# SBUF placement of the Pool pause scratch: the scoped memory overlays of the FFN and attention phases

A Trainium2 kernel in raw Bass, reviewed for correctness before it was run.

## The reference

~~~python
import numpy as np
import jax
import jax.numpy as jnp
def _softmax(x, axis=-1):
    return jax.nn.softmax(x, axis=axis)
def _gelu(x):
    return jax.nn.gelu(x, approximate=True)
def _silu(x):
    return jax.nn.silu(x)
def _sigmoid(x):
    return jax.nn.sigmoid(x)
def _layernorm(x, axis=-1, eps=1e-05):
    m = jnp.mean(x, axis=axis, keepdims=True)
    v = jnp.var(x, axis=axis, keepdims=True)
    return (x - m) / jnp.sqrt(v + eps)
def _scatter_add(tgt, idx, src, axis=0):
    return tgt.at[idx].add(src)
def _segment_sum(src, seg, n):
    return jax.ops.segment_sum(src, seg, n)
kernel_name = 'mk_macaron_d1_jaxref_r8_bceeae'
def setup_inputs(seed: int=0):
    np.random.seed(seed)
    _w = jnp.asarray
    def _L0_attn_setup():
        import jax, jax.numpy as jnp
        import numpy as np
        B, S, E, H = (2, 256, 128, 16)
        D = E // H
        key = jax.random.key(seed)
        ks = jax.random.split(key, 5)
        return {'hidden_states': jax.random.normal(ks[0], (B, S, E), dtype=jnp.float32), 'c_attn_w': jax.random.normal(ks[1], (E, 3 * E), dtype=jnp.float32) * 0.02, 'c_attn_b': jax.random.normal(ks[2], (3 * E,), dtype=jnp.float32) * 0.02, 'c_proj_w': jax.random.normal(ks[3], (E, E), dtype=jnp.float32) * 0.02, 'c_proj_b': jax.random.normal(ks[4], (E,), dtype=jnp.float32) * 0.02}
    _L0_attn_in = _L0_attn_setup()
    def _L0_ffn_setup():
        import jax, jax.numpy as jnp
        import numpy as np
        H, I, E_ROUTED, TOP_K = (128, 352, 7, 2)
        B, S = (4, 256)
        def _expert(h, g, u, d):
            return jnp.einsum('...i,hi->...h', jax.nn.silu(h @ g.T) * (h @ u.T), d)
        key = jax.random.key(seed)
        ks = jax.random.split(key, 10)
        sc = 0.02
        return {'x': jax.random.normal(ks[0], (B, S, H), dtype=jnp.float32), 'sg': jax.random.normal(ks[1], (I, H), dtype=jnp.float32) * sc, 'su': jax.random.normal(ks[2], (I, H), dtype=jnp.float32) * sc, 'sd': jax.random.normal(ks[3], (H, I), dtype=jnp.float32) * sc, 'rg': jax.random.normal(ks[4], (E_ROUTED, I, H), dtype=jnp.float32) * sc, 'ru': jax.random.normal(ks[5], (E_ROUTED, I, H), dtype=jnp.float32) * sc, 'rd': jax.random.normal(ks[6], (E_ROUTED, H, I), dtype=jnp.float32) * sc, 'wr': jax.random.normal(ks[7], (E_ROUTED, H), dtype=jnp.float32) * sc, 'rb': jnp.zeros((E_ROUTED,), dtype=jnp.float32)}
    _L0_ffn_in = _L0_ffn_setup()
    _d = {'L0_attn_hidden_states': _L0_attn_in['hidden_states'], 'L0_attn_c_attn_w': _L0_attn_in['c_attn_w'], 'L0_attn_c_attn_b': _L0_attn_in['c_attn_b'], 'L0_attn_c_proj_w': _L0_attn_in['c_proj_w'], 'L0_attn_c_proj_b': _L0_attn_in['c_proj_b'], 'L0_ffn_sg': _L0_ffn_in['sg'], 'L0_ffn_su': _L0_ffn_in['su'], 'L0_ffn_sd': _L0_ffn_in['sd'], 'L0_ffn_rg': _L0_ffn_in['rg'], 'L0_ffn_ru': _L0_ffn_in['ru'], 'L0_ffn_rd': _L0_ffn_in['rd'], 'L0_ffn_wr': _L0_ffn_in['wr'], 'L0_ffn_rb': _L0_ffn_in['rb']}
    _x0 = _d['L0_attn_hidden_states']
    _d['L0_attn_hidden_states'] = jax.random.normal(jax.random.fold_in(jax.random.key(seed), 1), (2, 1024, 128), dtype=_x0.dtype)
    del _x0
    return _d
def reference(L0_attn_hidden_states, L0_attn_c_attn_w, L0_attn_c_attn_b, L0_attn_c_proj_w, L0_attn_c_proj_b, L0_ffn_sg, L0_ffn_su, L0_ffn_sd, L0_ffn_rg, L0_ffn_ru, L0_ffn_rd, L0_ffn_wr, L0_ffn_rb):
    def _L0_attn_ref(hidden_states, c_attn_w, c_attn_b, c_proj_w, c_proj_b):
        import jax, jax.numpy as jnp
        import numpy as np
        B, S, E, H = (2, 256, 128, 16)
        D = E // H
        x = hidden_states
        b, s, _ = x.shape
        w_q, w_k, w_v = jnp.split(c_attn_w, 3, axis=1)
        q_b, k_b, v_b = jnp.split(c_attn_b, 3, axis=0)
        v = x @ w_v + v_b
        v = v.reshape(b, s, H, D).transpose(0, 2, 1, 3)
        q = (x @ w_q + q_b) @ w_k.T + k_b
        qh = q.reshape(b, s, H, D).transpose(0, 2, 1, 3)
        kh = x.reshape(b, s, H, D).transpose(0, 2, 1, 3)
        scale = 1.0 / jnp.float32(D) ** 0.5
        scores = jnp.einsum('bhqd,bhkd->bhqk', qh.astype(jnp.float32), kh.astype(jnp.float32)) * scale
        causal = jnp.tril(jnp.ones((s, s), dtype=bool))
        mask_value = jnp.finfo(jnp.float32).min
        scores = jnp.where(causal[None, None], scores, mask_value)
        probs = jax.nn.softmax(scores, axis=-1).astype(v.dtype)
        out = jnp.einsum('bhqk,bhkd->bhqd', probs, v)
        out = out.transpose(0, 2, 1, 3).reshape(b, s, E)
        out = out @ c_proj_w + c_proj_b
        return out
    def _L0_ffn_ref(x, sg, su, sd, rg, ru, rd, wr, rb):
        import jax, jax.numpy as jnp
        import numpy as np
        H, I, E_ROUTED, TOP_K = (128, 352, 7, 2)
        B, S = (4, 256)
        def _expert(h, g, u, d):
            return jnp.einsum('...i,hi->...h', jax.nn.silu(h @ g.T) * (h @ u.T), d)
        shared_out = _expert(x, sg, su, sd)
        logits = x @ wr.T + rb
        probs = jax.nn.softmax(logits, axis=-1)
        scores, idx = jax.lax.top_k(probs, TOP_K)
        scores = scores / scores.sum(axis=-1, keepdims=True)
        w = jnp.sum(scores[..., None] * jax.nn.one_hot(idx, E_ROUTED, dtype=x.dtype), axis=-2)
        out = shared_out
        for e in range(E_ROUTED):
            out = out + w[..., e:e + 1] * _expert(x, rg[e], ru[e], rd[e])
        return out
    x = L0_attn_hidden_states
    x = x + 0.5 * _L0_ffn_ref(_layernorm(x, axis=-1), L0_ffn_sg, L0_ffn_su, L0_ffn_sd, L0_ffn_rg, L0_ffn_ru, L0_ffn_rd, L0_ffn_wr, L0_ffn_rb)
    x = x + _L0_attn_ref(_layernorm(x, axis=-1), L0_attn_c_attn_w, L0_attn_c_attn_b, L0_attn_c_proj_w, L0_attn_c_proj_b)
    x = x + 0.5 * _L0_ffn_ref(_layernorm(x, axis=-1), L0_ffn_sg, L0_ffn_su, L0_ffn_sd, L0_ffn_rg, L0_ffn_ru, L0_ffn_rd, L0_ffn_wr, L0_ffn_rb)
    return x
_drawn_inputs = setup_inputs
def setup_inputs(seed=0):
    import zlib
    import numpy as np
    out = dict(_drawn_inputs(seed))
    spreads = {'L0_ffn_rb': (0.0, 0.8)}
    factors = {'L0_attn_c_attn_w': 8.0,
     'L0_attn_c_attn_b': 8.0,
     'L0_attn_c_proj_w': 8.0,
     'L0_attn_c_proj_b': 2.77,
     'L0_ffn_sg': 5.527,
     'L0_ffn_su': 5.253,
     'L0_ffn_sd': 5.278,
     'L0_ffn_rg': 8.0,
     'L0_ffn_ru': 8.0,
     'L0_ffn_rd': 8.0,
     'L0_ffn_wr': 8.0}
    for name, (base, spread) in spreads.items():
        noise = np.random.default_rng([zlib.crc32(name.encode()), seed]).standard_normal(out[name].shape)
        drawn = base * np.exp(spread * noise) if base else spread * noise
        out[name] = jnp.asarray(drawn.astype(out[name].dtype))
    for name, factor in factors.items():
        out[name] = (out[name] * factor).astype(out[name].dtype)
    return out
~~~

## The kernel before

This version failed with a data race:

~~~text
RaceCondition: Single-core race (core 0)
READ(keys1) without proper synchronization with prior op WRITE(m_rows) which is DVE instruction #502, but this READ is only synchronized with DVE instructions through #501.
Prior Instruction I-12773 : DVE TensorCopy wait:S[a_ring]>=41 out=[dt.float32r@m_rows_set+4096:[[128, 32], [1, 128]]] in=[dt.float32@psum_set+512:[[4096, 32], [1, 128]]]  update:S[a_taken]++1
Current Instruction I-4212 :  PE Matmult wait:S[a_taken]>=40 out=[dt.float32@psum_set:[[4096, 128], [1, 256]]] in=[dt.float32r@keys1_set:[[4096, 128], [1, 256]], dt.float32r@queries1_set+128:[[1024, 128], [1, 128]]] start_tensor_calc=True stop_tensor_calc=True tile_size=(128, 128) tile_position=(0, 0) 
~~~

Parts that the change does not touch are left out, as marked.

~~~python
from contextlib import ExitStack
import numpy as np
import concourse.bass as bass
from concourse import mybir
F32 = mybir.dt.float32
F32R = mybir.dt.float32r
BF16 = mybir.dt.bfloat16
ALU = mybir.AluOpType
ACT = mybir.ActivationFunctionType
AX = mybir.AxisListType
P = 128
BATCH, SEQ, EMB = 2, 1024, 128
HEADS, HDIM = 16, 8
TOKENS = BATCH * SEQ
TT = TOKENS // P
CHUNK = 512
NCH = TOKENS // CHUNK
TPC = CHUNK // P
HID, ROUTED = 352, 7
EXPERTS = ROUTED + 1
LN_EPS = 1e-5
SCALE = 1.0 / float(np.sqrt(HDIM))
MASKED = -1e30
GROUPS = BATCH * HEADS // 4
GPB = GROUPS // BATCH
KT = SEQ // P
NGATE = 8
def at(start, n):
    return slice(start, start + n) if isinstance(start, int) else bass.ds(start, n)
HT = [(0, P), (P, P), (2 * P, HID - 2 * P)]
GH, GL, UH, UL, DN = 0, HID, 2 * HID, 3 * HID, 4 * HID
WCOLS = 4 * HID + 3 * 2 * EMB
ACOLS = 3 * P
NJ = (2 * TOKENS + ROUTED * (P - 1)) // P
SPAN = 2 * TT
SPARES = TOKENS + NJ * P
HALF = TT // 2
PARTS = [(0, HALF), (HALF, TT)]
WHOLE = -(-(SEQ * 2 - ROUTED * (P - 1)) // P)
LISTS = [(0, WHOLE), (WHOLE, NJ - WHOLE)]
REGION = TOKENS + P
EXTRA = NJ - 2 * TOKENS // P
SORTED = ROUTED * REGION + EXTRA * P
BATCHES = [(0, 2)] + [(j, 4) for j in range(2, NJ, 4)]
assert sum(n for _, n in BATCHES) == NJ and WHOLE in [j for j, _ in BATCHES]
BATCH_OF = [b for b, (_, n) in enumerate(BATCHES) for _ in range(n)]
BEFORE = (13, 14)
JOBS = [[("s", t) for t in range(b)] + [("r", j) for j in range(NJ)] + [("s", t) for t in range(b, TT)]
        for b in BEFORE]
NQ = NJ + TT
def shared_done(f, c):
    order = [t for kind, t in JOBS[f] if kind == "s"]
    return max(n for n, t in enumerate(order) if t // TPC == c) + 1
def n_bank(k, c):
    return LATE_N_BANK[c] if k == 2 else N_BANKS[c % 2]
ONE_AT = (13, 16)
def at_bank(f, q):
    return AT_BANKS[q % 2 if q >= ONE_AT[f] else 0]
def batch_at(f, step):
    for b, (j, _) in enumerate(BATCHES):
        if step == BEFORE[f] + j - min(b, 2):
            return b
    return None
RING_Y = 8
ROW = EMB + 2
ID, CODE = EMB, EMB + 1
def ring_count(f, ring, j):
    return 16 * (f * len(range(j % ring, NJ, ring)) + j // ring + 1)
MAX_BANKS = [
    [(0, 0, 1, 0, True), (2, 0, 3, 1, True)],
    [(1, 0, 2, 0, True), (5, 4, 2, 2, True)],
    [(5, 0, 4, 0, False)],
    [(4, 0, 4, 0, False)],
    [(4, 4, 1, 0, True), (6, 4, 3, 1, True)],
    [(6, 0, 4, 0, False)],
    [(3, 0, 4, 0, True)],
    [(7, 0, 4, 0, False)],
    [(7, 4, 4, 0, True)],
]
NBANK = len(MAX_BANKS)
NMAX = 4 * NBANK
def max_slots():
    runs = {}
    for b, pieces in enumerate(MAX_BANKS):
        for i, _, n, at0, _ in pieces:
            lo, hi = runs.get(i, (99, 0))
            runs[i] = (min(lo, 4 * b + at0), max(hi, 4 * b + at0 + n))
    assert all(hi - lo == i + 1 for i, (lo, hi) in runs.items())
    return runs
UNITS = [(kt, half, tuple(range(j, j + per)))
         for kt in range(KT) for half in range(2) if kt < 4 * (half + 1)
         for per in [min(4, CHUNK // (CHUNK * (half + 1) - max(kt * P, CHUNK * half)))]
         for per in [(1, 1, 2, 2, 4)[per]]
         for j in range(0, 4, per)]
NU = len(UNITS)
FIRST_UNIT = [min(n for n, (kt, _, _) in enumerate(UNITS) if kt == k) for k in range(KT)] + [NU]
DIAGONAL_UNITS = [sum(1 for kt, half, _ in UNITS if kt == k and half == k // 4) for k in range(KT)]
LEAD = NMAX // 3
MT_LATER = 3
def ring_of_body(nxt, nxt2):
    a = [("max", 1, n) for n in range(LEAD, NMAX)] if nxt else []
    b = [("max", 2, n) for n in range(LEAD)] if nxt2 else []
    ring = a[:4] + [("out", -1, 1)] + a[4:] + b[:MT_LATER]
    if nxt:
        ring += [("mrow", 1, 0), ("mrow", 1, 1)]
    ring += b[MT_LATER:]
    ring.insert(min(len(ring), 34), ("out", 0, 0))
    return ring
RING_PROLOGUE = [("max", 0, n) for n in range(NMAX)] + [("max", 1, n) for n in range(MT_LATER)] + \
                [("mrow", 0, 0), ("mrow", 0, 1)] + [("max", 1, n) for n in range(MT_LATER, LEAD)]
LOOPED = GROUPS - 2
LOOP3 = LOOPED // 3
LOOP, LAST_BUT_ONE, LAST = 0, 1, 2
RINGS = [ring_of_body(True, True), ring_of_body(True, False), ring_of_body(False, False)]
ORDERS = [["URURURbURURURaURUR", "URURbURURaRURUR", "URURbURUaRURR", "URURbURaRUR", "URURaRURU", "URUaRR", "URaR",
           "URURaURURUURUU"],
          ["UURURbURURaURURUR", "URURbURURaRURUR", "URURbURUaRURR", "URURbURaRUR", "UUaRUUR", "UUa", "UaR",
           "UUaUUUUUU"],
          ["UURUEbEUUaUUUE", "UUbUEUaUU", "UUbUUaEU", "UUEbUaUE", "UUaUUE", "UaU", "URa", "aE"]]
RINGN = len(RINGS[LOOP])
RING0 = [len(RING_PROLOGUE), len(RING_PROLOGUE), len(RING_PROLOGUE) + len(RINGS[LAST_BUT_ONE]) - RINGN]
RING_END = RING0[LAST] + RINGN * (GROUPS - 1) + len(RINGS[LAST])
def count(p, u, each, more):
    return p * (3 * each) + (u * each + more)
def loads(p, u, d):
    return p + ((u + d) // 3 + 1)
G_BANK, U_BANK, Y_BANK, Z_BANK, R_BANK = (0, 1), (2, 3), 4, 6, 7
AT_BANKS = (5, 7)
N_BANKS = (5, 4)
RING, SLOTS, O_BANK = (0, 1, 2), (3, 4, 5), (6, 7)
TP_GROUPS = [(w, x) for x in range(EXPERTS) for w in ("g", "u", "d")]
NTP = len(TP_GROUPS)
TP_FIRST = 11
TP_BANK = [(0, 1, 2, 3, Z_BANK)[m % 5] if m < TP_FIRST else Z_BANK for m in range(NTP)]
RING_LAST = RING0[LAST] + RINGN * (GROUPS - 1)
EARLY_BANKS = [RING[((GROUPS - 1) % 3 * RINGN + RING0[LAST] + k) % 3] for k in range(3)]
PT_BANK = [EARLY_BANKS[1], EARLY_BANKS[2], 6, 7]
PM_BANK = [EARLY_BANKS[0], EARLY_BANKS[1], 6, 7]
LATE_N_BANK = [EARLY_BANKS[2], EARLY_BANKS[1], 6, 7]
R_BANKS = [[R_BANK, R_BANK], [EARLY_BANKS[0], R_BANK]]
TP_FREE = [max((p + 1 for p in range(m) if TP_BANK[p] == TP_BANK[m]), default=0) for m in range(NTP)]
N_CONST = 6
N_CONST2 = 7
N_SPARES = 4
N_GIVEN = 6
N_NAT = 13
N_SMALL, N_BIAS = 3, 5
N_CONST_DMA = 3
class Chip:
    pass
def place_memory(K, ctx):
    def sem(name):
        return ctx.enter_context(K.nc.semaphore(name))
    def sb(name, shape, dt=F32, scope=ctx):
        return scope.enter_context(K.nc.sbuf_tensor(name, shape, dt))
    K.z_dram = [K.nc.dram_tensor(f"z_rows{f}", (SORTED, ROW), F32, kind="Internal").ap() for f in range(2)]
    K.y_dram = [K.nc.dram_tensor(f"y_rows{f}", (SPARES + 2 * TOKENS, EMB), F32, kind="Internal").ap() for f in range(2)]
    K.q_dram = K.nc.dram_tensor("q_stack", (GROUPS * 4, 32, SEQ), F32, kind="Internal").ap()
    K.k_dram = K.nc.dram_tensor("k_stack", (GROUPS * 4, 32, SEQ), F32, kind="Internal").ap()
    K.out_tiles = K.result.rearrange("b (t p) e -> p (b t) e", p=P)
    K.x = sb("x", [P, TT, EMB])
    K.wall = sb("wall", [P, EXPERTS * WCOLS], F32R)
    K.small = {}
    for w in ("q", "k", "v", "p"):
        for part in ("h", "l"):
            K.small[w + part] = sb(f"w{w}_{part}", [P, EMB], F32R)
    K.rw = sb("rw", [P, 2 * NGATE], F32R)
    K.ident = sb("ident", [P, P])
    K.ident_b = sb("ident_b", [P, P], BF16)
    K.mask_b = sb("mask_b", [P, P], BF16)
    K.b_q = sb("b_q", [P, 1])
    K.b_k = sb("b_k", [P, 1])
    K.b_v = sb("b_v", [P, EMB])
    K.b_p = sb("b_p", [P, EMB])
    K.rb_row = sb("rb_row", [P, NGATE])
    K.rank = sb("rank", [P, NGATE])
    K.rank_i = sb("rank_i", [P, NGATE], mybir.dt.int32)
    K.lane_i = sb("lane_i", [P, 1], mybir.dt.int32)
    K.lane = sb("lane", [P, 1])
    K.stats = sb("stats", [P, 2, TPC, 6])
    K.mv = sb("mv", [P, 2, TPC, 2])
    K.var_e = sb("var_e", [P, 2, TPC])
    K.half_neg = sb("half_neg", [P, TPC])
    K.rstd = sb("rstd", [P, 2, TPC])
    K.m_neg = sb("m_neg", [P, 2, TPC])
    K.mr_neg = sb("mr_neg", [P, 2, TPC])
    K.z0 = sb("z0", [P, TPC, EMB])
    K.before_b = sb("before_b", [P, P], BF16)
    K.ones_b = sb("ones_b", [P, P], BF16)
    K.tile0 = sb("tile0", [P, NJ])
    K.ids = sb("ids", [P, TT])
    K.again = sb("again", [P, NGATE, TT])
    K.zero = sb("zero", [P, ROW])
    K.idle = sb("idle", [P, PAUSE], BF16)
    K.w = sb("w", [P, 2, TT])
    K.region = sb("region", [P, NGATE])
    K.spare = sb("spare", [P, NJ])
    K.rows_at = sb("rows_at", [P, NJ], mybir.dt.int32)
    K.d_run = sb("d_run", [P, NGATE * TT])
    K.d_cnt = sb("d_cnt", [P, N_CNT, NGATE])
    K.d_used = sb("d_used", [P, 1 + NGATE])
    K.pad_at = sb("pad_at", [P, ROUTED], mybir.dt.int32)
    K.to_row = sb("to_row", [P, NJ], mybir.dt.int32)
    K.slots = sb("slots", [P, SPAN], mybir.dt.int32)
    K.e_row = sb("e_row", [P, NJ])
    K.id_row = sb("id_row", [P, NJ])
    K.w_at = sb("w_at", [P, NJ], mybir.dt.int32)
    with ExitStack() as s:
        zt = [sb(f"zt_{part}", [P, TOKENS], F32R, scope=s) for part in ("h", "l")]
        with ExitStack() as s2:
            K.zrow = [sb("zrow", [P, TT, ROW], scope=s2), None]
            K.silu = sb("silu", [P, 2, HID], scope=s2)
            K.act = sb("act", [P, 2, ACOLS], scope=s2)
            K.at_h = sb("at_h", [P, 2, ACOLS], F32R, scope=s2)
            K.at_l = sb("at_l", [P, 2, ACOLS], F32R, scope=s2)
            with ExitStack() as s3:
                K.yc = sb("yc", [P, 2, 2, TPC, EMB], scope=s3)
            K.zg = sb("zg", [P, NJ, ROW], scope=s2)
            K.zs_h = sb("zs_h", [P, 2, CHUNK], F32R, scope=s2)
            K.zs_l = sb("zs_l", [P, 2, CHUNK], F32R, scope=s2)
            z1 = sb("z1", [P, TPC, EMB], scope=s2)
            K.ys = sb("ys", [P, RING_Y, EMB], scope=s2)
            K.nat_route = sb("nat_route", [P, P], scope=s2)
            K.col_i = sb("col_i", [P, 2 * NJ + TT], mybir.dt.int32, scope=s2)
            K.region_i = sb("region_i", [P, NGATE], mybir.dt.int32, scope=s2)
            with ExitStack() as s3:
                K.nat = {w: sb(f"nat_{w}", [P, EXPERTS, 3, EMB], scope=s3) for w in ("g", "u")}
                K.nat["d"] = sb("nat_d", [P, EXPERTS * HID + 32], scope=s3)
                K.nat_attn = sb("nat_attn", [P, 3 * EMB], scope=s3)
                K.nat_proj = sb("nat_proj", [P, EMB], scope=s3)
                rows = sb("rows", [32, 2, CHUNK], scope=s3)
                K.rows0, K.rows1 = rows[:, 0, :], rows[:, 1, :]
            with ExitStack() as s3:
                K.keys = [None, sb("keys1", [P, 4, SEQ], F32R, scope=s3), None]
                with ExitStack() as s4:
                    K.keys[0] = sb("keys0", [P, 4, SEQ], F32R, scope=s4)
                    K.keys[2] = sb("keys2", [P, 4, SEQ], F32R, scope=s4)
                with ExitStack() as s4:
                    zt_late = [sb(f"zt_late_{part}", [P, TOKENS], F32R, scope=s4) for part in ("h", "l")]
                    K.zt_h, K.zt_l = ([zt[part], zt[part], zt_late[part]] for part in range(2))
                    K.ao_f = sb("ao_f", [P, 2, CHUNK], scope=s4)
                    K.ao_h = sb("ao_h", [P, 2, CHUNK], F32R, scope=s4)
                    K.ao_l = sb("ao_l", [P, 2, CHUNK], F32R, scope=s4)
                    K.r_log = sb("r_log", [P, TT, NGATE], scope=s4)
                    K.r_exp = sb("r_exp", [P, TT, NGATE], scope=s4)
                    K.r_c = sb("r_c", [P, TT, NGATE], scope=s4)
                    K.r_w = sb("r_w", [P, TT, NGATE], scope=s4)
                    K.r_m = sb("r_m", [P, TT], scope=s4)
                    K.r_p2 = sb("r_p2", [P, TT], scope=s4)
                    K.r_sel = sb("r_sel", [P, 2 * TT * NGATE], BF16, scope=s4)
                    K.d_pos = sb("d_pos", [P, NGATE * TT], scope=s4)
                    K.d_slot = sb("d_slot", [P, TT], scope=s4)
                    K.d_end = sb("d_end", [P, LISTS[1][1], ROUTED], scope=s4)
                    K.d_raw = sb("d_raw", [P, 2, LISTS[1][1]], scope=s4)
        with ExitStack() as s2:
            K.q1_f = sb("q1_f", [P, 2, CHUNK], scope=s2)
            K.q1_h = sb("q1_h", [P, 2, CHUNK], F32R, scope=s2)
            K.q1_l = sb("q1_l", [P, 2, CHUNK], F32R, scope=s2)
            K.q_f = sb("q_f", [P, 2, CHUNK], scope=s2)
            K.q_h = sb("q_h", [P, 2, CHUNK], F32R, scope=s2)
            K.q_l = sb("q_l", [P, 2, CHUNK], F32R, scope=s2)
    with ExitStack() as s:
        K.zrow[1] = sb("zrow_late", [P, TT, ROW], scope=s)
    zrows = [[rows[:, c * TPC:(c + 1) * TPC, 0:EMB] for c in range(NCH)] for rows in K.zrow]
    K.z = [zrows[0], [K.z0[:, :, :], z1[:, :, :]] * 2, zrows[1]]
    with ExitStack() as s:
        K.o_all = sb("o_all", [P, GROUPS + 1, KT, 32], scope=s)
        K.probs = sb("probs", [P, 2, 4, SEQ], scope=s)
        K.vg = sb("vg", [P, KT, 4, 32], scope=s)
        K.queries = [sb(f"queries{u}", [P, SEQ], F32R, scope=s) for u in range(3)]
        K.v_all = sb("v_all", [P, GROUPS, KT, 32], scope=s)
        K.ot = sb("ot", [P, 2, CHUNK], scope=s)
        K.rsum = sb("rsum", [P, 16, 1], scope=s)
        K.mxp = sb("mxp", [P, 4, 4 * NBANK], scope=s)
        K.nmax = sb("nmax", [P, 4, KT], scope=s)
        K.mm_hl = sb("mm_hl", [P, 4, 2, KT], F32R, scope=s)
        K.m_rows = sb("m_rows", [64, P], F32R, scope=s)
    K.psum = ctx.enter_context(K.nc.psum_tensor("psum", [P, 8, CHUNK], F32))
    K.ld = {n: sem(f"ld_{n}") for n in ("nat", "nat2", "small", "bias", "const", "out")}
    K.ld_x = [sem(f"ld_x{b}") for b in range(BATCH)]
    K.passed = sem("passed")
    K.consts = sem("consts")
    K.tp_pe, K.tp_hi, K.tp_lo = sem("tp_pe"), sem("tp_hi"), sem("tp_lo")
    K.sw_hi, K.sw_lo = sem("sw_hi"), sem("sw_lo")
    K.padded, K.blank, K.cleared, K.padded0 = sem("padded"), sem("blank"), sem("cleared"), sem("act_padded")
    K.NS = [{n: sem(f"n{k}_{n}") for n in
                  ("bn", "mv", "rstd", "z", "tr", "hi", "lo")} for k in range(3)]
    K.RS = {n: sem(f"r_{n}") for n in ROUTE_STEPS}
    K.FF = [{n: sem(f"f{k}_{n}") for n in
                 ("up", "silu", "act", "tr", "hi", "lo", "down", "yev", "xs", "ids", "zt", "zhi", "zlo", "mix")} for k in range(2)]
    K.z_sc = [sem(f"z_sc{h}") for h in range(2)]
    K.spares, K.given = sem("spares"), sem("given")
    K.numbered, K.rows_known = sem("numbered"), sem("rows_known")
    K.blank_rows = [sem(f"blank_rows{f}") for f in range(2)]
    K.z_ld = [sem(f"z_ld{b}") for b in range(len(BATCHES))]
    K.y_st = [sem(f"y_st{v}") for v in range(RING_Y)]
    K.y_ld = [sem(f"y_ld{c}") for c in range(NCH)]
    K.consts2 = sem("consts2")
    K.rested, K.rests = sem("rested"), 0
    K.A = {n: sem(f"a_{n}") for n in
            ("q1", "q1f", "q1h", "q1l", "q", "qf", "qh", "ql", "v", "vev", "init",
             "ring", "taken", "mm", "sp", "ex", "mk", "pv", "oev", "vg", "ready", "nm", "rs", "vi", "og", "otr", "oh", "ol", "op", "bp", "xup")}
    K.q_st = [sem(f"q_st{c}") for c in range(NCH)]
    K.k_st = [sem(f"k_st{c}") for c in range(NCH)]
    K.ld_k = [sem(f"ld_k{u}") for u in range(3)]
    K.ld_r = [sem(f"ld_r{u}") for u in range(3)]
def bank(K, n):
    return K.psum[:, n, :]
def alone(K, e):
    e.sem_inc(K.passed, 1)
def norm_stats_dve(K, k, c):
    e, v = K.nc.vector, c % 2
    if k == 1:
        e.wait_ge(K.FF[0]["mix"], 2 * (c + 1))
    if c > 1:
        e.wait_ge(K.NS[k]["z"], c - 1)
    for t in range(TPC):
        e.bn_stats(K.stats[:, v, t, :], K.x[:, c * TPC + t, :]).then_inc(K.NS[k]["bn"], 1)
    e.wait_ge(K.NS[k]["bn"], TPC * (c + 1))
    for t in range(TPC):
        ins = e.bn_aggr(K.mv[:, v, t, :], K.stats[:, v, t, :])
    ins.then_inc(K.NS[k]["mv"], 1)
def norm_rstd_pool(K, k, c):
    e, v = K.nc.gpsimd, c % 2
    e.wait_ge(K.NS[k]["mv"], c + 1)
    e.tensor_scalar(K.var_e[:, v, :], K.mv[:, v, :, 1], LN_EPS, None, ALU.add).then_inc(K.NS[k]["rstd"], 1)
    if z_on_act(k, c):
        e.tensor_scalar(K.m_neg[:, v, :], K.mv[:, v, :, 0], -1.0, None, ALU.mult).then_inc(K.NS[k]["rstd"], 1)
    else:
        e.sem_inc(K.NS[k]["rstd"], 1)
    e.wait_ge(K.NS[k]["rstd"], 4 * c + 2)
    e.tensor_tensor(K.rstd[:, v, :], K.var_e[:, v, :], K.half_neg[:, :], ALU.pow).then_inc(K.NS[k]["rstd"], 1)
    if z_on_act(k, c):
        e.wait_ge(K.NS[k]["rstd"], 4 * c + 3)
        e.tensor_tensor(K.mr_neg[:, v, :], K.m_neg[:, v, :], K.rstd[:, v, :], ALU.mult).then_inc(K.NS[k]["rstd"], 1)
    else:
        e.sem_inc(K.NS[k]["rstd"], 1)
def z_on_act(k, c):
    return k < 2 or c >= 2
def norm_z_act(K, k, c):
    e, v = K.nc.scalar, c % 2
    e.wait_ge(K.NS[k]["rstd"], 4 * c + 4)
    if c > 1 and k == 1:
        e.wait_ge(K.NS[k]["tr"], c - 1)
    for t in range(TPC):
        ins = e.activation(K.z[k][c][:, t, :], K.x[:, c * TPC + t, :], ACT.Identity, bias=K.mr_neg[:, v, t:t + 1],
                           scale=K.rstd[:, v, t:t + 1])
    ins.then_inc(K.NS[k]["z"], 1)
def norm_z_dve(K, k, c):
    e, v = K.nc.vector, c % 2
    e.wait_ge(K.NS[k]["rstd"], 4 * c + 4)
    e.wait_ge(K.NS[k]["mv"], c + 1)
    for t in range(TPC):
        ins = e.tensor_scalar(K.z[k][c][:, t, :], K.x[:, c * TPC + t, :], K.mv[:, v, t, 0:1],
                              K.rstd[:, v, t:t + 1], ALU.subtract, ALU.mult)
    ins.then_inc(K.NS[k]["z"], 1)
def norm_tr_pe(K, k, c):
    e = K.nc.tensor
    if k == 1 and c == 0:
        e.wait_ge(K.FF[0]["yev"], NQ)
    e.wait_ge(K.NS[k]["z"], c + 1)
    if c > 1:
        e.wait_ge(K.NS[k]["lo"], c - 1)
    for t in range(TPC):
        ins = e.transpose(bank(K, n_bank(k, c))[:, t * P:(t + 1) * P], K.z[k][c][:, t, :], K.ident[:, :])
    ins.then_inc(K.NS[k]["tr"], 1)
def norm_hi_act(K, k, c):
    K.nc.scalar.wait_ge(K.NS[k]["tr"], c + 1)
    K.nc.scalar.copy(K.zt_h[k][:, c * CHUNK:(c + 1) * CHUNK], bank(K, n_bank(k, c))).then_inc(K.NS[k]["hi"], 1)
def norm_lo_dve(K, k, c):
    cols = slice(c * CHUNK, (c + 1) * CHUNK)
    K.nc.vector.wait_ge(K.NS[k]["hi"], c + 1)
    K.nc.vector.tensor_tensor(K.zt_l[k][:, cols], bank(K, n_bank(k, c)), K.zt_h[k][:, cols].bitcast(F32), ALU.subtract)\
     .then_inc(K.NS[k]["lo"], 1)
def part_of(f, c):
    return next(h for h, (t0, t1) in enumerate(PARTS) if t0 <= c * TPC < t1)
def logits_pe(K, f, k, c):
    e = K.nc.tensor
    if f == 0 and c == 0:
        e.wait_ge(K.sw_lo, 2)
    e.wait_ge(K.NS[k]["lo"], c + 1)
    if f == 1 and c == 0:
        e.wait_ge(K.A["xup"], 2)
    if f == 1 and c == 2:
        e.wait_ge(K.NS[k]["lo"], NCH)
    if f == 0 and c == 2:
        e.wait_ge(K.RS["slot"], routed(0, 0, "slot", 1))
    for t in range(c * TPC, (c + 1) * TPC):
        dst = bank(K, R_BANKS[f][part_of(f, c)])[:, t * 2 * NGATE:(t + 1) * 2 * NGATE]
        zh, zl = K.zt_h[k][:, t * P:(t + 1) * P], K.zt_l[k][:, t * P:(t + 1) * P]
        e.matmul(dst, zh, K.rw[:, :], start=True, stop=True, skip_group_check=True)
        ins = e.matmul(dst[:, 0:NGATE], zl, K.rw[:, 0:NGATE], start=False, stop=True, skip_group_check=True)
    ins.then_inc(K.RS["log"], 1)
ROUTE_STEPS = {"log": NCH, "neg": 1, "exp": 1, "step": 11, "w": 4, "pos": 1, "cnt": 10, "slot": 5, "at": 6}
def routed(f, h, name, n):
    return (2 * f + h) * ROUTE_STEPS[name] + n
def logits_done(f, h):
    return f * NCH + PARTS[h][1] // TPC
def chosen(K, f, h):
    t0, t1 = PARTS[h]
    flat = K.r_sel[:, 2 * t0 * NGATE:2 * t1 * NGATE]
    return flat.rearrange("p (r t e) -> p r t e", r=2, e=NGATE)
def router_dve(K, f, h):
    e, s, (t0, t1) = K.nc.vector, K.RS, PARTS[h]
    n, ts = t1 - t0, slice(t0, t1)
    code = K.zrow[f][:, ts, CODE]
    r_log, r_exp, r_c, r_w = (v[:, ts, :] for v in (K.r_log, K.r_exp, K.r_c, K.r_w))
    r_m, r_p2, sel = K.r_m[:, ts], K.r_p2[:, ts], chosen(K, f, h)
    def wide_of(v):
        return v.unsqueeze(2).to_broadcast([P, n, NGATE])
    if f == 0 and h == 0:
        e.wait_ge(K.ld["bias"], 16 * N_BIAS)
    e.wait_ge(s["log"], logits_done(f, h))
    logits = bank(K, R_BANKS[f][h])[:, t0 * 2 * NGATE:t1 * 2 * NGATE].rearrange("p (t e) -> p t e", e=2 * NGATE)
    e.tensor_tensor(r_log, logits[:, :, 0:NGATE], K.rb_row[:, :].unsqueeze(1).to_broadcast([P, n, NGATE]),
                    ALU.add).then_inc(s["w"], 1)
    e.wait_ge(s["w"], routed(f, h, "w", 1))
    e.tensor_tensor(r_log, r_log, logits[:, :, NGATE:], ALU.add).then_inc(s["step"], 1)
    e.wait_ge(s["step"], routed(f, h, "step", 1))
    e.tensor_reduce(r_m, r_log, AX.X, ALU.max).then_inc(s["step"], 1)
    e.wait_ge(s["step"], routed(f, h, "step", 2))
    e.tensor_tensor(r_c, r_log, wide_of(r_m), ALU.subtract).then_inc(s["neg"], 1)
    rank = K.rank[:, :].unsqueeze(1).to_broadcast([P, n, NGATE])
# ... lines 424 to 463 left out
BIG = float(3 * 2 ** 29)
N_CNT = 12
FIRST_HALF, FIRST_AT, ROUNDED, TILED, ENDS, TAKEN, STEPS, JUMPS, TOTAL, LEFT, GAPS, PADS = range(N_CNT)
# ... lines 467 to 760 left out
PAUSE = 3 * P
# ... lines 762 to 773 left out
def pause_pool(K):
    rested_pool(K)
    K.nc.gpsimd.memset(K.idle[:, :], 0.0).then_inc(K.rested, 1)
    K.rests += 1
def rested_pool(K):
# ... lines 779 to 1409 left out
EARLY_PE = (("proj_tr", 0), ("proj_tr", 1), ("proj", 0), ("proj", 1), ("norm_tr", 0), ("norm_tr", 1),
            ("logits", 0), ("logits", 1), ("places", 0))
EARLY_ACT = {(0, 2): (("proj", 0),), (0, 4): (("proj", 1),), (2, 3): (("norm_hi", 0),), (3, 2): (("norm_hi", 1),),
             (5, 0): (("router", 0),)}
EARLY_DVE = (("proj_lo", 0), ("proj_lo", 1), ("x", 0), ("stats", 0), ("x", 1), ("stats", 1), ("z", 0), ("z", 1),
             ("norm_lo", 0), ("norm_lo", 1))
FRONT_PE = {3: (("places", 1),)}
FRONT_DVE = {0: (("router", 1),), 2: (("lists", 0),), 4: (("places", 1),), 5: (("lists", 1),)}
TAIL_PE = {1: (("proj_tr", 2), ("proj_tr", 3)), 2: (("proj", 2),), 3: (("proj", 3),), 5: (("norm_tr", 2),),
           6: (("norm_tr", 3),), 8: (("logits", 2), ("logits", 3)), 11: (("places", 1),)}
TAIL_ACT = {0: (("gather", 2), ("gather", 3)), 1: (("proj", 2), ("proj", 3)), 4: (("z", 2),),
            5: (("z", 3), ("norm_hi", 2)), 6: (("norm_hi", 3),), 9: (("router", 1),)}
TAIL_DVE = {0: (("places", 0),), 1: (("proj_lo", 2), ("proj_lo", 3)), 2: (("x", 2), ("stats", 2)),
# ... lines 1423 to 1464 left out
def build(nc, tokens, attn_w, attn_b, proj_w, proj_b, gate_s, up_s, down_s, gate_r, up_r, down_r,
          route_w, route_b, result):
    K = Chip()
# ... lines 1468 to 1614 left out
_INS = ["attn_hidden_states", "attn_c_attn_w", "attn_c_attn_b", "attn_c_proj_w", "attn_c_proj_b",
        "ffn_sg", "ffn_su", "ffn_sd", "ffn_rg", "ffn_ru", "ffn_rd", "ffn_wr", "ffn_rb"]
def kernel(**inputs):
# ... lines 1618 to 1621 left out
    for name in _INS:
        a = np.ascontiguousarray(inputs["L0_" + name])
        arrays["in_" + name] = a
        args.append(nc.dram_tensor("in_" + name, a.shape, mybir.dt.from_np(a.dtype), kind="ExternalInput").ap())
    out = nc.dram_tensor("out", (BATCH, SEQ, EMB), F32, kind="ExternalOutput").ap()
# ... lines 1627 to 1630 left out
~~~

## The change

The kernel lays out SBUF by hand with nested scopes, so FFN buffers and attention buffers share addresses in different phases. The scratch that Pool clears to pass time is taken out of the permanent area and placed in the FFN scope, in front of the routing scratch and the keys. Every scope then starts 768 bytes lower while the keys keep their address, so the attention scratch ends below `keys1` instead of reaching into it. No instruction and no semaphore is changed.

~~~diff
--- before.py
+++ after.py
@@ -190,9 +190,8 @@
     K.tile0 = sb("tile0", [P, NJ])
     K.ids = sb("ids", [P, TT])
     K.again = sb("again", [P, NGATE, TT])
     K.zero = sb("zero", [P, ROW])
-    K.idle = sb("idle", [P, PAUSE], BF16)
     K.w = sb("w", [P, 2, TT])
     K.region = sb("region", [P, NGATE])
     K.spare = sb("spare", [P, NJ])
     K.rows_at = sb("rows_at", [P, NJ], mybir.dt.int32)
@@ -219,8 +218,9 @@
             K.zs_h = sb("zs_h", [P, 2, CHUNK], F32R, scope=s2)
             K.zs_l = sb("zs_l", [P, 2, CHUNK], F32R, scope=s2)
             z1 = sb("z1", [P, TPC, EMB], scope=s2)
             K.ys = sb("ys", [P, RING_Y, EMB], scope=s2)
+            K.idle = sb("idle", [P, PAUSE], BF16, scope=s2)
             K.nat_route = sb("nat_route", [P, P], scope=s2)
             K.col_i = sb("col_i", [P, 2 * NJ + TT], mybir.dt.int32, scope=s2)
             K.region_i = sb("region_i", [P, NGATE], mybir.dt.int32, scope=s2)
             with ExitStack() as s3:
~~~

## The check

The check is the build for the chip, then a run in the instruction-level simulator with its race detector on. The run must end, and the outputs must be finite and agree with the reference within bounds. The ways it can end:

A. it passes
B. a data race: two accesses to the same memory (SBUF, PSUM or DRAM) that nothing orders, a PSUM bank conflict among them
C. a semaphore race: a wait that different increments can meet, or an increment or clear that is not ordered with a wait and can change what the wait sees
D. deadlock or hang: instructions wait on each other for ever, whether the build finds the cycle, the simulator stops, or the run times out
E. NaN or inf turns up in an output or on the way
F. wrong values: finite, but they differ from the reference by more than the check allows
G. a read of memory that was never written or still holds another tile's data, or an access out of bounds
H. the build refuses the kernel: no space, an operand or instruction that the hardware rules do not allow, or a check of the builder such as low-precision accumulation
I. the chip stops the program with an error

## The review, before the run

Only addresses change, so the review recomputes the layout in bytes per partition. Offsets are from the base where the scopes start, assuming stack allocation rounded up to 32 bytes.

**First scope, up to the keys.** The two `zt` take 16384, `zrow` 8320, `silu` 2816 and `act`/`at_h`/`at_l` 9216. `yc` is released before `zg`. With NJ = 4985 // 128 = 38, `zg` is 38·130·4 = 19760, rounded to 19776. `zs_h`/`zs_l` take 8192, `z1` 2048 and `ys` 4096, so `ys` ends at 70848. Before the change `nat_route` (512), `col_i` (368, rounded to 384) and `region_i` (32) followed, putting `keys1` at 71776.

**Attention scope.** `o_all` 9216, `probs` 32768, `vg` 4096, `queries` 12288, `v_all` 8192, `ot` 4096, `rsum` 64. Then `mxp` is 70720–71296, `nmax` 71296–71424, `mm_hl` 71424–71680 and `m_rows` 71680–72192.

**The reported race.** `m_rows` ran 416 bytes into `keys1` (448 without rounding), which matches the report. The wait `a_ring>=41` is also consistent: 36 + 3 + 2 prologue entries end at `("mrow", 0, 1)`.

**After the change.** `idle` is 3·128·2 = 768 bytes. The base drops by 768 and the keys gain 768 relative to it, so `keys1` starts at 72544 (72512 without rounding). That is at least 320 bytes past the end of `m_rows`. The overlap is removed under either rounding. `keys0`, `keys2`, `nat`, `zt_late`, `ao_*`, `r_*` and the scoped `d_*` also start at or above that point, so none meets the attention scope.

**New overlays.**
- `idle` is now 70848–71616. It lies on most of `mxp`, all of `nmax` and most of `mm_hl`. This place deserves the least trust.
- `nat_route` is now 71616–72128, over the end of `mm_hl` and most of `m_rows`. It is routing-weight scratch, consumed before attention.
- `col_i` starts at 72128 and shares 64 bytes with `m_rows`. Before the change it already shared bytes with `nmax`, `mm_hl` and `m_rows`.
- `region_i` no longer meets any attention buffer.

**Is Pool's memset of `idle` ordered with the maxima?**
- FFN 1 pauses: Pool later issues `norm_rstd_pool(K, 1, c)`. ACT waits on `rstd`, PE on `z`, ACT on `tr`, and DVE on `hi` in `norm_lo_dve`. The first `mxp` writes come after that, so Pool's earlier memsets are ordered through the chain.
- The attention loop: `K.rests += 1` is a Python count made at emission. A pause inside the rolled loop would increment `rested` more often than `K.rests` records, so pauses are unlikely there. The helper is also defined after the routing section rather than with the attention schedule.
- FFN 2 pauses: `RINGS[LAST]` is `ring_of_body(False, False)`, which holds no `max` or `mrow`, so these buffers die before the last body's late work. Pool's first late step waits on `K.NS[2]["mv"]` from DVE. DVE reaches it after taking the last `mrow` results, so PE's reads of `mm_hl` are covered too.
- The remaining doubt is a pause in an unrolled attention body or prologue in the omitted code. That would race with DVE on `mxp`.

**Checked and found safe.**
- Space: the first branch keeps its total and the others shrink by 768, so the peak does not grow.
- FFN buffers ahead of `idle` (`zg`, `ys`, `act` and so on) keep their position relative to attention, since both moved together.
- The second scope (`q1_f` … `q_l`) ends at 40960, far below `idle`.
- `zrow_late` keeps its alignment with `o_all` and `zt`.
- In the visible code `idle` is only written, so no uninitialised read arises from it. 768 is a multiple of 32, so operand alignment is kept.
- Semaphore counts, PSUM banks and arithmetic are unchanged.

The earlier race stopped the run in the attention prologue, so later phases of this version have not been exercised. That leaves some risk unrelated to the move.

Chances: A 0.75, B 0.15, C 0.01, D 0.02, E 0.01, F 0.03, G 0.01, H 0.01, I 0.01.

Forecast: A.

## The result

The version failed with a semaphore race.

~~~text
SemaphoreRace: Pool (I-11353) increments semaphore 135:n2_rstd from 5 to 6 and is not ordered after DVE (I-13543)'s wait for it >= 4, which can be met by Pool (I-11346) (incremented it to 3) and also by this update: on hardware the wait may pass after either.
~~~

## The repair

A later version passed the same check. Against the failing version:

~~~diff
--- before.py
+++ after.py
@@ -317,30 +317,29 @@
     for t in range(TPC):
         e.bn_stats(K.stats[:, v, t, :], K.x[:, c * TPC + t, :]).then_inc(K.NS[k]["bn"], 1)
     e.wait_ge(K.NS[k]["bn"], TPC * (c + 1))
     for t in range(TPC):
         ins = e.bn_aggr(K.mv[:, v, t, :], K.stats[:, v, t, :])
     ins.then_inc(K.NS[k]["mv"], 1)
 def norm_rstd_pool(K, k, c):
     e, v = K.nc.gpsimd, c % 2
     e.wait_ge(K.NS[k]["mv"], c + 1)
-    e.tensor_scalar(K.var_e[:, v, :], K.mv[:, v, :, 1], LN_EPS, None, ALU.add).then_inc(K.NS[k]["rstd"], 1)
+    done = K.NS[k]["rstd"]
+    e.tensor_scalar(K.var_e[:, v, :], K.mv[:, v, :, 1], LN_EPS, None, ALU.add).then_inc(done, 1)
     if z_on_act(k, c):
-        e.tensor_scalar(K.m_neg[:, v, :], K.mv[:, v, :, 0], -1.0, None, ALU.mult).then_inc(K.NS[k]["rstd"], 1)
+        e.tensor_scalar(K.m_neg[:, v, :], K.mv[:, v, :, 0], -1.0, None, ALU.mult).then_inc(done, 1)
+        e.wait_ge(done, 4 * c + 2)
+        e.tensor_tensor(K.rstd[:, v, :], K.var_e[:, v, :], K.half_neg[:, :], ALU.pow).then_inc(done, 1)
+        e.wait_ge(done, 4 * c + 3)
+        e.tensor_tensor(K.mr_neg[:, v, :], K.m_neg[:, v, :], K.rstd[:, v, :], ALU.mult).then_inc(done, 1)
     else:
-        e.sem_inc(K.NS[k]["rstd"], 1)
-    e.wait_ge(K.NS[k]["rstd"], 4 * c + 2)
-    e.tensor_tensor(K.rstd[:, v, :], K.var_e[:, v, :], K.half_neg[:, :], ALU.pow).then_inc(K.NS[k]["rstd"], 1)
-    if z_on_act(k, c):
-        e.wait_ge(K.NS[k]["rstd"], 4 * c + 3)
-        e.tensor_tensor(K.mr_neg[:, v, :], K.m_neg[:, v, :], K.rstd[:, v, :], ALU.mult).then_inc(K.NS[k]["rstd"], 1)
-    else:
-        e.sem_inc(K.NS[k]["rstd"], 1)
+        e.wait_ge(done, 4 * c + 1)
+        e.tensor_tensor(K.rstd[:, v, :], K.var_e[:, v, :], K.half_neg[:, :], ALU.pow).then_inc(done, 3)
 def z_on_act(k, c):
     return k < 2 or c >= 2
 def norm_z_act(K, k, c):
     e, v = K.nc.scalar, c % 2
     e.wait_ge(K.NS[k]["rstd"], 4 * c + 4)
     if c > 1 and k == 1:
         e.wait_ge(K.NS[k]["tr"], c - 1)
     for t in range(TPC):
         ins = e.activation(K.z[k][c][:, t, :], K.x[:, c * TPC + t, :], ACT.Identity, bias=K.mr_neg[:, v, t:t + 1],
~~~

## Why

The fault is in `norm_rstd_pool`, in the branch for chunks whose z is not made on ACT. `z_on_act` returns `k < 2 or c >= 2`, so this is k = 2 with c = 0 and c = 1. The placement diff does not touch these lines. They were already faulty in the earlier version, whose run stopped at the `keys1` race.

For such a chunk Pool issues, in code order:
1. `e.tensor_scalar(K.var_e...)`, which adds 1 on completion.
2. `e.sem_inc(K.NS[k]["rstd"], 1)`.
3. the wait for `4 * c + 2`.
4. the `ALU.pow` that writes `K.rstd`, which adds 1 on completion.
5. a second `e.sem_inc(K.NS[k]["rstd"], 1)`.

The two `sem_inc` calls stand in for the Pool operations that the ACT branch has. A `sem_inc` is not tied to any Pool operation's completion. The Trainium skill, page "PSUM — Partial Sum Buffer", says that semaphore operations run on the sequencer, which waits only until earlier instructions are dispatched. The second `sem_inc` can therefore land before the pow has finished.

DVE reads the result in `norm_z_dve` after `e.wait_ge(K.NS[k]["rstd"], 4 * c + 4)`, which is 4 for c = 0. The four increments of chunk 0 should meet it. Leave out chunk 0's pow and count what can still arrive:
- Chunk 0's `tensor_scalar` and its two `sem_inc` calls give 3.
- Chunk 1's first `sem_inc` gives 4.

So the value 4 can be reached without the pow.

Nothing holds Pool's chunk 1 behind DVE's wait. Before chunk 1's first two increments `norm_rstd_pool` waits only for `mv` at `c + 1`; Pool's full schedule is not printed, but the message shows that nothing else orders it. `EARLY_DVE` lists `("stats", 1)` before `("z", 0)`, so DVE issues the `bn_aggr` that raises `mv` to 2 before it reaches the wait for 4. That is the message: an update from 5 to 6 is not ordered after the wait for 4, and could itself meet it.

If the wait in step 3 holds Pool's queue, the increment to 3 is chunk 0's pow or its trailing `sem_inc`. The increment from 5 to 6 is chunk 1's `tensor_scalar` or its first `sem_inc`.

Chunk 1's own wait for 8 is tighter. Without chunk 1's pow only 7 increments come before it, and chunk 2 has no `sem_inc`; its increments come from Pool operations queued behind that pow.

The cure is the new `else` branch: `e.wait_ge(done, 4 * c + 1)` followed by the pow with `.then_inc(done, 3)`. Both `sem_inc` calls are gone, and every increment comes from a Pool operation's completion. Without chunk 0's pow the most that can arrive is the one from chunk 0's `tensor_scalar`, which is 1, since chunk 1's is queued behind that pow. Chunk 1's pow waits for 5 and cannot run early. Only the completed pow can bring the value to 4. The ordering itself is repaired, so the check is not merely silenced.

The wait drops from `4 * c + 2` to `4 * c + 1` because only one increment now precedes the pow. The total per chunk stays 4, so the later thresholds still hold.

The name `done` and the regrouped ACT branch issue the same operations, waits and increments as before, and have no part in the cure. The repair leaves the placement of `idle` alone and that version passed, so the check found no fault in the move itself.

## On a chip

Yes, it can do harm: DVE could pass its wait while the pow is in flight and scale chunk 0 with whatever `K.rstd[:, 0, :]` held before, giving wrong values with no error. This rests on the code and on the statement in the Trainium skill, page "PSUM — Partial Sum Buffer", that sequencer increments do not wait for engine completion. No chip run is shown, so how often it would happen is unknown.

## The review in hindsight

The review settled the placement question correctly, and its arithmetic held: the `keys1` race was not reported again, and the later passing version keeps the same layout.

It went wrong in what it drew from a true sentence, "Semaphore counts, PSUM banks and arithmetic are unchanged." It filed this under "Checked and found safe", which treats unchanged as correct. It had noted that "later phases of this version have not been exercised", yet gave C only 0.01.

It came close to the fault. It wrote that "Pool's first late step waits on `K.NS[2]["mv"]` from DVE", and that step is the function at fault.

Reading that function's `else` lines would have shown a `sem_inc` right after the `ALU.pow`. Two further steps would have pointed to the race. One was to count the increments that can arrive without the pow, which reach 4 with chunk 1's first `sem_inc`. The other was to see in `EARLY_DVE` that `("stats", 1)` comes before `("z", 0)`, which lets Pool start chunk 1 before DVE's wait has passed.

## What to carry to other kernels

When the earlier version stopped at a first error, code past that point has proved nothing, so check its waits even if the change does not touch it. Treat a bare semaphore increment after an engine operation, with no wait for that operation and no drain between them, as unordered with that operation's completion. For each wait, leave out the producer that matters and add up every other increment that can arrive, the next trip's included; if the sum reaches the threshold, the wait does not guard that producer. Padding a count on the producing instruction ties it to completion, as `.then_inc(done, 3)` does here. That form passed this check, but the Trainium skill, page "Trainium Kernel Development and Optimization", says that compute semaphores must increment by 1, so settle that point before relying on a larger increment on a chip.
